# A change to a kernel

A Trainium2 kernel in raw Bass. Each change is traced through the code before it is run; then its result is given, and at the end why.

## The inputs

The reference program's inputs, by name, type and shape:

~~~text
x: float32 [8, 128, 512]
ctx_4096: float32 [8, 128, 512]
fside_Bx32xSxS2_0: float32 [8, 32, 128, 128]
mask_BxSxS2_bk0: bool [8, 128, 128]
L0_attn_up_w: float32 [128, 512]
L0_attn_gate_w: float32 [128, 512]
L0_attn_local_point: float32 [128]
L0_attn_local_approx_output: float32 [512, 128]
L0_attn_fuse_weight: float32 [512, 128, 6]
L0_attn_discount_factor: float32 [6]
L0_attn_ffn_gate_w: float32 [1248, 512]
L0_attn_ffn_up_w: float32 [1248, 512]
L0_attn_ffn_down_w: float32 [512, 1248]
L0_xattn_Wq: float32 [512, 4096]
L0_xattn_Wk: float32 [512, 4096]
L0_xattn_Wv: float32 [512, 4096]
L0_xattn_Wo: float32 [4096, 512]
L0_ffn_W_org: float32 [512, 512]
L0_ffn_lora_down: float32 [8, 512, 64]
L0_ffn_lora_up: float32 [8, 64, 512]
L0_ffn_lora_keys: float32 [8, 128]
L0_ffn_Wq: float32 [128, 512]
L1_attn_qkv_w: float32 [12288, 512]
L1_attn_out_w: float32 [512, 4096]
L1_attn_gate_w: float32 [4096, 512]
L1_attn_norm_w: float32 [4096]
L1_xattn_Wq: float32 [512, 512]
L1_xattn_Wk: float32 [512, 128]
L1_xattn_Wv: float32 [512, 128]
L1_xattn_Wo: float32 [512, 512]
L1_ffn_weight_q3: int8 [8192, 12]
L1_ffn_weight_norm: float32 [8192, 1]
L1_ffn_bias: float32 [512]
~~~

## The kernel

This version passes the check below. Parts that the changes do not touch are left out, as marked.

~~~python
import numpy as np
import concourse.bass as bass
from concourse import mybir
from contextlib import ExitStack
FP32 = mybir.dt.float32
F32R = mybir.dt.float32r
I32 = mybir.dt.int32
U8 = mybir.dt.uint8
ACT = mybir.ActivationFunctionType
ALU = mybir.AluOpType
AX = mybir.AxisListType
P = 128
# ... lines 13 to 21 left out
HG = 16
# ... lines 23 to 26 left out
PJ_PER = dict(ln=B, taylor=4, ffn=FG * 8, l0x=HG * 16, l0f=8, l1a=HG * 20, l1xv=4, l1x=4 * KC, l1f=4)
PJ_ORDER = ["ln0", "taylor", "ffn", "ln1", "l0x", "ln2", "l0f", "ln3", "l1a", "l1xv", "ln4", "l1x", "l1f", "ln5"]
OU_PER = dict(taylor=B, ffn=FG * B, l0x=HG * B, l0f=2 * B, l1a=HG * B, l1x=B, l1f=B)
OU_ORDER = ["taylor", "ffn", "l0x", "l0f", "l1a", "l1x", "l1f"]
CONSTS_IN = ["identity", "local_point", "discount", "bias", "lora_keys", "lora_wq", "expert_rows", "norm_w",
             "one", "block_mask", "q3", "q3_norm"]
FFN_STEPS = [("F", 0), ("F", 1), ("O", 0), ("F", 2), ("O", 1), ("F", 3), ("O", 2), ("O", 3)]
L0X_STEPS = [("T", 0), ("F", 0), ("V", 0), ("T", 1), ("F", 1), ("O", 0), ("V", 1), ("T", 2), ("F", 2), ("O", 1),
             ("V", 2), ("T", 3), ("F", 3), ("O", 2), ("V", 3), ("F", 4), ("S", 0), ("O", 3), ("F", 5), ("F", 6),
             ("F", 7)]
L1A_STEPS = [("F", 0), ("V", 0), ("F", 1), ("O", 0), ("V", 1), ("F", 2), ("O", 1), ("V", 2), ("F", 3), ("O", 2),
             ("V", 3), ("F", 4), ("O", 3), ("F", 5), ("S", 0), ("F", 6), ("F", 7), ("F", 8), ("F", 9)]
def halves(engine, groups, half, tail=True):
    last = groups - 1
    half((0, 0), None)
    with engine.Fori(0, last) as i:
        half((i, 1), (i, 0))
        half((i + 1, 0), (i, 1))
    half((last, 1), (last, 0))
    if tail:
        half(None, (last, 1))
def pairs(engine, pair):
    pair(0, True, False)
    with engine.Fori(1, B // 2 - 1) as i:
        pair(i, False, False)
    pair(B // 2 - 1, False, True)
def starts(order, per):
    at, out = 0, {}
    for name in order:
        out[name] = at
        at += per["ln" if name[:2] == "ln" else name]
    return out
PJ = starts(PJ_ORDER, PJ_PER)
HI = starts(PJ_ORDER, {k: v if k in ("ln", "l1x", "l1f") else 2 if k == "l1xv" else 0 for k, v in PJ_PER.items()})
OU = starts(OU_ORDER, OU_PER)
SC = dict(l0x=0, l1a=HG * B, l1x=2 * HG * B)
PV = dict(l0x=0, l1a=HG * B, l1x=2 * HG * B)
TP = dict(l0x=0, l1x=HG * B)
SLOT = dict(
    taylor=[0] * 5,
    ffn=[1, 1, 1],
    l0x=[1 + FG, 1 + FG, 1 + FG, 1],
    l0f=[1 + FG + HG, 1 + FG + HG, 1 + FG + HG, 1 + HG, 1],
    l0f_up=2 + FG + HG,
    l1a=[3 + FG + HG, 2 + FG + HG, 2 + FG + HG, 2 + HG, 2],
    l1x=[3 + FG + 2 * HG, 2 + FG + 2 * HG, 2 + FG + 2 * HG, 2 + 2 * HG, 2 + HG],
    l1x_o=[3 + FG + 2 * HG, 3 + FG + 2 * HG],
)
def build(nc, a):
    ctx = ExitStack()
    with ctx:
        def sb(name, shape, dt=FP32):
            return ctx.enter_context(nc.sbuf_tensor(name, shape, dt))
        def psum(name):
            return ctx.enter_context(nc.psum_tensor(name, [P, 512], FP32))
        def sem(name):
            return ctx.enter_context(nc.semaphore(name))
        RAW = sb("raw", [P, NSLOT, PIECE])
        WH = sb("w_hi", [P, NSLOT, PIECE], F32R)
        WL = sb("w_lo", [P, NSLOT, PIECE], F32R)
        X = sb("x", [P, B, D])
        XTH = sb("xt_hi", [P, KC, T], F32R)
        XTL = sb("xt_lo", [P, KC, T], F32R)
        CH = sb("ctx_hi", [P, KC, T], F32R)
        CL = sb("ctx_lo", [P, KC, T], F32R)
        NA = 3840
        with ExitStack() as shared:
            QK = shared.enter_context(nc.sbuf_tensor("queries_keys", [P, 4, 512], FP32))
            VT = shared.enter_context(nc.sbuf_tensor("values", [P, HB, 256], FP32))
            TA = shared.enter_context(nc.sbuf_tensor("probs_turned", [P, 2, 256], FP32))
        AH = sb("act_hi", [P, NA], F32R)
        with ExitStack() as shared:
            SQ = shared.enter_context(nc.sbuf_tensor("sumsq", [P, B, 256], FP32))
            G = shared.enter_context(nc.sbuf_tensor("gate", [P, 2, 512], FP32))
        AL = sb("act_lo", [P, NA], F32R)
        with ExitStack() as shared:
            FS = shared.enter_context(nc.sbuf_tensor("side", [P, 2, HB, 2, S], FP32))
        KXH = sb("keys_hi", [P, 2, 512], F32R)
        KXL = sb("keys_lo", [P, 2, 512], F32R)
        with ExitStack() as shared:
            M = shared.enter_context(nc.sbuf_tensor("mask_bias", [P, B, S], FP32))
            MI = shared.enter_context(nc.sbuf_tensor("mask_int", [P, B, S // 4], I32))
# ... lines 109 to 116 stand in the diff
        DT = sb("decay", [P, 256])
        IDN = sb("identity", [P, P])
        BIAS = sb("bias", [P, D])
        Q3 = sb("q3_packed", [P, 4, 16 * 3], I32)
        QN = sb("q3_norm", [P, 4, 16])
        QT = sb("q3_tmp", [P, 4, 64], I32)
        QU = sb("q3_tmp2", [P, 4, 64], I32)
        QN2 = sb("q3_norm2", [P, 64])
        ST = sb("bn_stats", [P, B, 6])
        MV = sb("bn_mean_var", [P, B, 2])
        VE = sb("var_eps", [P, B])
        SD = sb("std", [P, B])
        RS = sb("rstd", [P, B])
        LP = sb("local_point", [P, 1])
        DC = sb("discount", [P, 6])
        CE = sb("coef_exp", [P, 6])
        MX = sb("row_max", [P, 4, 4])
        NM = sb("neg_max", [P, 4, 4])
        SU = sb("row_sum", [P, 4, 2])
        SM = sb("row_sum_min", [P, 2])
        RC = sb("row_recip", [P, 4 * GQ])
        KEYS = sb("lora_keys", [P, E])
        LQ = sb("lora_wq", [P, KC, P])
        SEL = sb("expert_rows", [E, KC, P])
        XM = sb("x_sum", [P, KC, B])
        XM2 = sb("x_sum_lo", [P, KC, B])
        XM3 = sb("x_sum_all", [P, KC, B])
        LQT = sb("lora_q", [P, B])
        LS = sb("lora_exp", [B, E])
        LSM = sb("lora_stats", [B, 4])
        LCO = sb("lora_coef", [B, E])
        LCT = sb("lora_coef_t", [E, B])
        LCR = sb("lora_coef_rows", [P, KC, B])
        NW = sb("norm_w", [P, 2 * HG])
        ONE = sb("one", [P, 1])
        BM = sb("block_mask", [P, GQ])
        SS = sb("mean_sq", [P, B])
        SSD = sb("mean_sq_std", [P, B])
        YR = sb("y_scale", [P, B])
        pj = [psum("pj0"), psum("pj1")]
        sc = [psum("sc0"), psum("sc1")]
        tp = psum("tp")
        pv = psum("pv")
        ou = [psum("ou0"), psum("ou1")]
        consts_in, x_in, fs_in, mask_in = sem("consts_in"), sem("x_in"), [sem("fs_in0"), sem("fs_in1")], sem("mask_in")
        dt_in, out_done = sem("dt_in"), sem("out_done")
        w_in = [sem(f"w_in{s}") for s in range(NSLOT)]
        ta_used = sem("ta_used")
        w_hi = [sem(f"w_hi{s}") for s in range(NSLOT)]
        w_ready = [sem(f"w_ready{s}") for s in range(NSLOT)]
        dve_gate = sem("dve_gate")
        c_in, c_hi, c_ready = [sem("c_in0"), sem("c_in1")], sem("c_hi"), sem("c_ready")
        passed = sem("passed")
        ln_stat, ln_aggr, ln_var, ln_std, ln_rstd, ln_x = (sem(n) for n in
            ("ln_stat", "ln_aggr", "ln_var", "ln_std", "ln_rstd", "ln_x"))
        pj_full, pj_hi, pj_done = sem("pj_full"), sem("pj_hi"), sem("pj_done")
        ou_full, x_done = sem("ou_full"), sem("x_done")
        sc_full, sc_done = sem("sc_full"), sem("sc_done")
        tp_full, pt_hi, tp_done = sem("tp_full"), sem("pt_hi"), sem("tp_done")
        pv_full, ct_hi, pv_done = sem("pv_full"), sem("ct_hi"), sem("pv_done")
        ce_ready, ta_d, ta_k, ta_t, ta_hi, ta_lo = (sem(n) for n in
            ("ce_ready", "ta_d", "ta_k", "ta_t", "ta_hi", "ta_lo"))
        ff_sg, ff_hi, ff_lo = (sem(n) for n in ("ff_sg", "ff_hi", "ff_lo"))
        m_ready, fm_ready = sem("m_ready"), [sem("fm_ready0"), sem("fm_ready1")]
        sx_nm, sx_exp, sx_sm, sx_rc, sx_pn = (sem(n) for n in ("sx_nm", "sx_exp", "sx_sm", "sx_rc", "sx_pn"))
        lf_sum, lf_pe, lf_v, lf_a, lf_hi, lf_lo = (sem(n) for n in
            ("lf_sum", "lf_pe", "lf_v", "lf_a", "lf_hi", "lf_lo"))
        la_ssq = sem("la_ssq")
        y_zero, la_sg, la_gt, la_sqa, la_gfhi, la_gflo = (
            sem(n) for n in ("y_zero", "la_sg", "la_gt", "la_sqa", "la_gfhi", "la_gflo"))
        la_ss, la_v, la_a, la_y = sem("la_ss"), sem("la_v"), sem("la_a"), sem("la_y")
        pads_zero, pad_ready, on_done, lx_pn = (sem(n) for n in ("pads_zero", "pad_ready", "on_done", "lx_pn"))
        kr_full, kr_hi, kr_lo, kx_ready, lx_sum, lx_nm, lx_exp, lx_rc, lx_on = (sem(n) for n in
            ("kr_full", "kr_hi", "kr_lo", "kx_ready", "lx_sum", "lx_nm", "lx_exp", "lx_rc", "lx_on"))
        dq, w_deq, bias_added = sem("dq"), sem("w_deq"), sem("bias_added")
        def f32(ap):
            return ap.bitcast(FP32)
        def wslot(t, s, cols):
            return t[:, s, :].rearrange("p (c n) -> p c n", n=cols)
        def wpair(t, slots, c, cols):
            return wslot(t, slots[c // 2], cols)[:, c % 2, :]
        def heads_of(which, h, j):
# ... lines 199 to 219 left out
        def part(t, j):
# ... lines 221 to 229 left out
        block = ctx.enter_context(nc.Block())
        CONSTS = [IDN[:], LP[:], DC[:], BIAS[:], KEYS[:], LQ[:], SEL[:], NW[:], ONE[:], BM[:], Q3[:], QN[:]]
        @block.sync
        def _(sp):
            def load(s, k, src):
                if not isinstance(k, int) or k > 0:
# ... lines 236 to 248 left out
            sp.dma_start(MI[:], a["mask"]).then_inc(mask_in, 16)
# ... lines 250 to 260 left out
            with sp.Fori(0, HG) as i:
# ... lines 262 to 270 left out
            with sp.Fori(0, HG) as i:
# ... lines 272 to 277 left out
            for n, s in enumerate(WO_SLOTS):
# ... lines 279 to 284 left out
        def _(pool):
# ... lines 286 to 316 left out
            def add_masks(i):
                for hf in range(2):
                    pool.wait_ge(fs_in[hf], i * 16 + 16)
                    for h in range(2):
                        pool.tensor_tensor(FS[:, hf, :, h, :], FS[:, hf, :, h, :], M[:, hf * HB:(hf + 1) * HB, :],
                                           ALU.add).then_inc(fm_ready[hf], 1)
            for s, ahead in enumerate((6, 4, 0)):
# ... lines 324 to 326 left out
            with pool.Fori(1, HG) as i:
# ... lines 328 to 343 left out
            with pool.Fori(1, HG) as i:
                for s in (1, 2, 3, 0, 4):
                    split_lo(s, i + SLOT["l1a"][s])
            def both_heads(hf):
                at = slice(hf * HB, (hf + 1) * HB)
                pool.wait_ge(la_sqa, (HG - 1) * B + (hf + 1) * HB + 2)
                pool.tensor_tensor(SQ[:, at, 0:S], SQ[:, at, 0:S], SQ[:, at, S:2 * S], ALU.add).then_inc(la_ssq, 1)
# ... lines 351 to 357 left out
            for n, pads in enumerate(PADS):
# ... lines 359 to 366 left out
            def pair(i, first, last):
# ... lines 368 to 373 left out
                def block_keys(n, part):
                    t, kx = ((CH, KXH), (CL, KXL))[part]
                    if part == 0:
# ... lines 377 to 399 left out
        def _(pe):
# ... lines 401 to 405 left out
            def pj_free(n):
                if not isinstance(n, int) or n >= 2:
                    pe.wait_ge(pj_done, n - 1)
            def ou_free(n):
                if not isinstance(n, int) or n >= 2:
# ... lines 411 to 484 left out
            def l0x_half(now, before):
                for kind, n in L0X_STEPS:
                    if kind in "FS" and now:
                        i, hf = now
                    elif kind in "TVO" and before:
# ... lines 490 to 498 left out
                    elif kind == "F":
# ... lines 500 to 502 left out
                    elif kind == "S":
# ... lines 504 to 510 left out
                    elif kind == "T":
                        pe.wait_ge(sx_pn, t + 1)
                        pe.wait_ge(tp_done, t + 2)
                        for h in range(2):
                            last = pe.transpose(turned_probs(n)[:, h * S:(h + 1) * S],
                                                part(PR, n)[:, h * S:(h + 1) * S], IDN[:])
                        last.then_inc(tp_full, 1)
                    elif kind == "V":
# ... lines 519 to 536 left out
            halves(pe, HG, l0x_half)
# ... lines 538 to 580 left out
            def l1a_step(now, before, kind, n):
                if now if kind in "FS" else before:
# ... lines 583 to 592 left out
                    elif kind == "F":
# ... lines 594 to 596 left out
                    elif kind == "S":
# ... lines 598 to 604 left out
                    elif kind == "V":
# ... lines 606 to 609 left out
                        for h in range(2):
                            last = pe.matmul(pv[:, h * S:(h + 1) * S], VT[:, n, h * S:(h + 1) * S],
                                             part(PR, n)[:, h * S:(h + 1) * S], start=True, stop=True)
# ... lines 613 to 623 left out
            halves(pe, HG, l1a_half, tail=False)
# ... lines 625 to 640 left out
            def tail(kind, n):
                for k, m in L1A_STEPS:
                    if (k, m) == (kind, n):
                        l1a_step(None, (HG - 1, 1), kind, n)
# ... lines 645 to 671 left out
            pe.wait_ge(pv_done, PV["l1a"] + HG * B + 1)
# ... lines 673 to 682 left out
            def pair(i, first, last):
# ... lines 684 to 729 left out
                for m in range(16):
# ... lines 731 to 738 left out
                    if m == 12:
                        if first:
                            for n, s in enumerate(WO_SLOTS):
# ... lines 742 to 767 left out
        def _(act):
# ... lines 769 to 814 left out
            def l0x_half(now, before):
                for kind, n in L0X_STEPS:
                    if kind in "FS" and now:
                        i, hf = now
                    elif kind in "TVO" and before:
# ... lines 820 to 823 left out
                    def exps(j):
                        act.wait_ge(sx_nm, i * B + (hf * HB + j + 9))
                        for h in range(2):
                            p = part(PR, j)[:, h * S:(h + 1) * S]
# ... lines 828 to 841 left out
                    elif kind == "O":
# ... lines 843 to 845 left out
                    elif kind == "S":
                        exps(0)
                        exps(1)
                    elif kind == "T":
# ... lines 850 to 855 left out
            halves(act, HG, l0x_half)
# ... lines 857 to 872 left out
            def l1a_step(now, before, kind, n):
                if now if kind in "FS" else before:
# ... lines 875 to 883 left out
                    elif kind == "F":
                        m, bank = nth(PJ["l1a"], i, 20, hf * 10 + n)
                        act.wait_ge(pj_full, m + 1)
                        if n in (4, 5):
                            if not isinstance(i, int) or i or hf:
# ... lines 889 to 897 left out
                    elif kind == "V":
# ... lines 899 to 904 left out
            halves(act, HG, l1a_half, tail=False)
# ... lines 906 to 916 left out
            for n in range(HB):
                l1a_step(None, (HG - 1, 1), "V", n)
                l1a_step(None, (HG - 1, 1), "O", n)
# ... lines 920 to 935 left out
            for n, s in enumerate(WO_SLOTS):
# ... lines 937 to 950 left out
                    act.wait_ge(tp_full, n + 1)
                    act.wait_ge(pv_full, i * 16 + (PV["l1x"] + m - 1))
                    act.activation(AH[:, PT1 + bank * 512:PT1 + (bank + 1) * 512], tp[:], ACT.Copy).then_inc(pt_hi, 1)
                def heads(bb):
                    act.wait_ge(pv_full, i * 16 + (PV["l1x"] + 8 * bb + 8))
                    act.wait_ge(ou_full, i * 2 + (OU["l1x"] + bb))
                    act.activation(AH[:, ON1:ON1 + 512], (pv, ou[1])[bb % 2][:], ACT.Copy).then_inc(lx_on, 1)
                if first:
                    for c in range(KC):
                        queries(c)
                    exps(0)
                for m in range(16):
                    if not (last and m == 15):
                        exps(m + 1)
                    if m == 0 and not first:
                        queries(3)
                    if m in (10, 12, 14) and not last:
                        queries(KC + (m - 10) // 2)
                    if not (first and m == 0):
                        turned_hi(m - 1)
                    if m == 2 and not first:
                        heads(-1)
                    if m == 10:
                        heads(0)
                if last:
                    turned_hi(15)
                    heads(1)
            pairs(act, pair)
            for c in range(KC):
                fill = nth(PJ["l1f"], 0, 0, c)
                hi(fill, wpair(WH, L1F_SLOTS, c, 512), pj[fill[1]][:])
            layer_norm(5)
        @block.vector
        def _(dve):
            def lo(fill, hi_at, dst, src, hi_part, scale=None):
                dve.wait_ge(pj_hi, hi_at + 1)
                if scale is None:
                    dve.tensor_tensor(dst, src, f32(hi_part), ALU.subtract).then_inc(pj_done, 1)
                else:
                    dve.scalar_tensor_tensor(dst, src, scale, f32(hi_part), ALU.mult, ALU.subtract).then_inc(pj_done, 1)
            def add_output(n, bank, dst):
                dve.wait_ge(ou_full, n + 1)
                dve.tensor_tensor(dst, dst, ou[bank][:], ALU.add).then_inc(x_done, 1)
            def add_output_b(n, bank, b):
                add_output(n, bank, X[:, b, :])
            def add_last(n, bank, b):
                add_output(n, bank, X[:, b, :])
                dve.wait_ge(x_done, n + 1)
                dve.bn_stats(ST[:, b, :], X[:, b, :]).then_inc(ln_stat, 1)
            def layer_norm(l):
                if l:
                    dve.wait_ge(x_done, OU[{1: "l0x", 2: "l0f", 3: "l1a", 5: "l1f"}[l]])
                if l == 0:
                    for b in range(B):
                        dve.bn_stats(ST[:, b, :], X[:, b, :]).then_inc(ln_stat, 1)
                deviation(l)
                normed(l)
            def deviation(l):
                dve.wait_ge(ln_stat, B * (l + 1))
                for b in range(B):
                    last = dve.bn_aggr(MV[:, b, :], ST[:, b, :])
                last.then_inc(ln_aggr, 1)
                dve.wait_ge(ln_aggr, l + 1)
                dve.tensor_scalar(VE[:], MV[:, :, 1], EPS, None, ALU.add).then_inc(ln_var, 1)
            def normed(l, between=None):
                dve.wait_ge(ln_std, l + 1)
                dve.reciprocal(RS[:], SD[:]).then_inc(ln_rstd, 1)
                dve.wait_ge(ln_rstd, l + 1)
                def turned(b):
                    n, bank = nth(PJ[f"ln{l}"], 0, 0, b)
                    at = (slice(None), slice(None), slice(b * S, (b + 1) * S))
                    lo((n, bank), HI[f"ln{l}"] + b, XTL[at], pj[bank][:].rearrange("p (c s) -> p c s", c=KC), XTH[at])
                for b in range(B):
                    if b >= 2:
                        dve.wait_ge(pj_full, PJ[f"ln{l}"] + b - 1)
                    dve.tensor_scalar(PR[:, b % 2, :], X[:, b, :], MV[:, b, 0:1], RS[:, b:b + 1],
                                      ALU.subtract, ALU.mult).then_inc(ln_x, 1)
                    if b == 1 and between:
                        between()
                    if b >= 2:
# ... lines 1031 to 1064 stand in the diff
                dve.wait_ge(w_deq, 3 * part + 2)
                dve.tensor_tensor(wg, wg, norm[:, g].unsqueeze(2).broadcast_to((P, 16, 32)), ALU.subtract).then_inc(w_deq, 1)
            dve.sem_inc(sc_done, 2)
            dve.sem_inc(tp_done, 2)
            dve.sem_inc(pv_done, 1)
            dve.sem_inc(sx_nm, B)
            dve.sem_inc(la_sqa, 2)
            dve.sem_inc(on_done, 1)
            dve.wait_ge(x_in, 32)
            dve.wait_ge(ce_ready, 1)
            layer_norm(0)
            def taylor_outputs(hf):
                for b in range(HB):
                    dve.wait_ge(ou_full, OU["taylor"] + hf * HB + b + 1)
                    xb = X[:, hf * HB + b, :]
                    dve.tensor_tensor(xb, xb, taylor_banks[hf][b][:], ALU.add).then_inc(x_done, 1)
            for hf in range(2):
                up, delta, keep = TY[0], TY[1], TY[2]
                n0, bank0 = nth(PJ["taylor"], 0, 0, 2 * hf)
                dve.wait_ge(pj_full, n0 + 1)
                if hf:
                    dve.wait_ge(ta_lo, TAYLOR)
                dve.tensor_copy(up, pj[bank0][:]).then_inc(ta_t, 1)
                dve.wait_ge(pj_full, n0 + 2)
                dve.wait_ge(ta_t, hf * TAYLOR + 1)
                dve.tensor_scalar(delta, pj[1 - bank0][:], LP[:], None, ALU.subtract).then_inc(ta_d, 1)
                dve.wait_ge(ta_d, hf + 1)
                dve.tensor_scalar(keep, delta, -2.5, None, ALU.is_ge).then_inc(pj_done, 1)
                dve.wait_ge(pj_done, n0 + 1)
                dve.scalar_tensor_tensor(keep, delta, 2.5, keep, ALU.is_le, ALU.mult).then_inc(pj_done, 1)
                if hf:
                    taylor_outputs(0)
                for m in range(TAYLOR):
                    if m + 1 < TAYLOR:
                        src, dst = TY[3 * (m % 2)], TY[3 * ((m + 1) % 2)]
                        dve.wait_ge(ta_t, hf * TAYLOR + m + 1)
                        if hf * TAYLOR + m:
                            dve.wait_ge(ta_lo, hf * TAYLOR + m)
                        if m + 1 == 5:
                            dve.tensor_tensor(dst, src, delta, ALU.mult).then_inc(ta_k, 1)
                            dve.wait_ge(ta_k, hf + 1)
                            dve.tensor_tensor(dst, dst, keep, ALU.mult).then_inc(ta_t, 1)
                        else:
                            dve.tensor_tensor(dst, src, delta, ALU.mult).then_inc(ta_t, 1)
                    dve.wait_ge(ta_hi, hf * TAYLOR + m + 1)
                    if m:
                        dve.scalar_tensor_tensor(grp(AL, m), TY[3 * (m % 2)], CE[:, m - 1:m], f32(grp(AH, m)),
                                                 ALU.mult, ALU.subtract).then_inc(ta_lo, 1)
                    else:
                        dve.tensor_tensor(grp(AL, m), TY[0], f32(grp(AH, m)), ALU.subtract).then_inc(ta_lo, 1)
                if hf:
                    taylor_outputs(1)
            def ffn_half(now, before):
                def chunk_lo(i, hf, j):
                    dve.wait_ge(ff_hi, i * 4 + (2 * hf + j + 1))
                    g = 2 * hf + j
                    dve.tensor_tensor(grp(AL, g), HF[j], f32(grp(AH, g)), ALU.subtract).then_inc(ff_lo, 1)
                for kind, f in FFN_STEPS:
                    if kind == "F" and now:
                        i, hf = now
                        j = f // 2
                        n, bank = nth(PJ["ffn"], i, 8, hf * 4 + f)
                        if f % 2 == 0:
                            dve.wait_ge(ff_sg, i * 4 + (2 * hf + j + 1))
                            dve.wait_ge(pj_done, n)
                            dve.tensor_tensor(HF[j], pj[bank][:], SG, ALU.mult).then_inc(pj_done, 1)
                            if j:
                                chunk_lo(i, hf, 0)
                        else:
                            dve.wait_ge(pj_full, n + 1)
                            dve.wait_ge(pj_done, n)
                            dve.tensor_tensor(HF[j], HF[j], pj[bank][:], ALU.mult).then_inc(pj_done, 1)
                    if kind == "O" and before:
                        if now and f == 2:
                            chunk_lo(*now, 1)
                        i, hf = before
                        m, bank = nth(OU["ffn"], i, B, hf * HB + f)
                        (add_last if isinstance(i, int) and i == FG - 1 else add_output_b)(m, bank, hf * HB + f)
                if now and not before:
                    chunk_lo(*now, 1)
            halves(dve, FG, ffn_half)
            dve.wait_ge(mask_in, 16)
# ... lines 1147 to 1153 stand in the diff
                    dve.wait_ge(fm_ready[hf], i * 2 + 2)
                    dve.wait_ge(sc_full, i * B + (hf * HB + 2 * (j // 2) + 2))
                    dve.sem_inc(dve_gate, 1)
                    for h in range(2):
                        last = dve.tensor_tensor_reduce(
                            out=part(PR, j)[:, h * S:(h + 1) * S], in0=score(j)[:, h * S:(h + 1) * S],
                            in1=FS[:, hf, j, h, :], scale=1.0, scalar=-3e38, op0=ALU.add, op1=ALU.max,
                            accum_out=MX[:, j, h:h + 1])
                    last.then_inc(sc_done, 1)
                    dve.wait_ge(sc_done, t + 3)
                    dve.tensor_scalar(NM[:, j, 0:2], MX[:, j, 0:2], -1.0, MASKED / 10,
                                      ALU.mult, ALU.min).then_inc(sx_nm, 1)
                def normalise(i, hf, j):
                    t = i * B + (hf * HB + j)
                    dve.wait_ge(sx_exp, t + 1)
                    dve.tensor_scalar(SM[:], SU[:, j, :], 1e-30, None, ALU.max).then_inc(sx_sm, 1)
                    dve.wait_ge(sx_sm, t + 1)
                    dve.reciprocal(RC[:, 0:2], SM[:]).then_inc(sx_rc, 1)
                    dve.wait_ge(sx_rc, t + 1)
                    p = part(PR, j).rearrange("p (h s) -> p h s", h=2)
                    dve.tensor_tensor(p, p, RC[:, 0:2].unsqueeze(2).broadcast_to((P, 2, S)), ALU.mult).then_inc(sx_pn, 1)
                for kind, n in L0X_STEPS:
                    if kind in "FS" and now:
                        i, hf = now
                    elif kind in "TVO" and before:
                        i, hf = before
                        t = i * B + (hf * HB + n)
                    else:
                        continue
                    if kind == "F":
                        if n in (5, 6):
                            biased_max(i, hf, n - 3)
                    elif kind == "S":
                        biased_max(i, hf, 0)
                        biased_max(i, hf, 1)
                        normalise(i, hf, 0)
                    elif kind == "T":
                        if n + 1 < HB:
                            normalise(i, hf, n + 1)
                    elif kind == "V":
                        dve.wait_ge(ct_hi, t + 1)
                        dve.tensor_tensor(tile_b(AL), pv[:, 0:256], f32(tile_b(AH)), ALU.subtract).then_inc(pv_done, 1)
                    else:
                        m, bank = nth(OU["l0x"], i, B, hf * HB + n)
                        (add_last if isinstance(i, int) and i == HG - 1 else add_output_b)(m, bank, hf * HB + n)
            halves(dve, HG, l0x_half)
            dve.wait_ge(pj_done, PJ["ln2"])
            layer_norm(2)
            dve.wait_ge(pj_done, PJ["ln2"] + B)
            for dst, t in ((XM, XTH), (XM2, XTL)):
                dve.tensor_reduce(dst[:].rearrange("p c b -> p (c b)"),
                                  f32(t[:]).rearrange("p c (b s) -> p (c b) s", b=B), axis=AX.X, op=ALU.add).then_inc(lf_sum, 1)
            dve.wait_ge(lf_sum, 2)
            dve.tensor_tensor(XM3[:], XM[:], XM2[:], ALU.add).then_inc(lf_sum, 1)
            for b in range(B):
                n, bank = nth(OU["l0f"], 0, 0, b)
                add_output(n, bank, X[:, b, :])
            dve.wait_ge(lf_pe, 1)
            dve.tensor_scalar(LQT[:], sc[0][:, 0:B], 1.0 / S, None, ALU.mult).then_inc(lf_v, 1)
            dve.wait_ge(lf_pe, 2)
            dve.tensor_reduce(LSM[:, 0:1], sc[1][0:B, 0:E], axis=AX.X, op=ALU.max).then_inc(lf_v, 1)
            dve.wait_ge(lf_v, 2)
            dve.tensor_scalar(LSM[:, 1:2], LSM[:, 0:1], -P ** -0.5, None, ALU.mult).then_inc(lf_v, 1)
            dve.wait_ge(lf_a, 1)
            dve.reciprocal(LSM[:, 3:4], LSM[:, 2:3]).then_inc(lf_v, 1)
            dve.wait_ge(lf_v, 4)
            dve.tensor_scalar(LCO[:], LS[:], LSM[:, 3:4], None, ALU.mult).then_inc(lf_v, 1)
            dve.wait_ge(lf_pe, 3)
            dve.tensor_copy(LCT[:], sc[0][0:E, 0:B]).then_inc(lf_v, 1)
            dve.wait_ge(lf_pe, 4)
            dve.tensor_copy(LCR[:].rearrange("p c b -> p (c b)"), sc[1][:, 0:KC * B]).then_inc(lf_v, 1)
            dve.wait_ge(lf_v, 7)
            for hf in range(2):
                for e in range(KC):
                    n, bank = nth(PJ["l0f"], 0, 0, hf * 4 + e)
                    dve.wait_ge(pj_full, n + 1)
                    dve.tensor_tensor(TY[bank].rearrange("p (b s) -> p b s", b=HB),
                                      pj[bank][:].rearrange("p (b s) -> p b s", b=HB),
                                      LCR[:, e, hf * HB:(hf + 1) * HB].unsqueeze(2).broadcast_to((P, HB, S)),
                                      ALU.mult).then_inc(pj_done, 1)
                    dve.wait_ge(lf_hi, hf * 4 + e + 1)
                    dve.tensor_tensor(grp(AL, e), TY[bank], f32(grp(AH, e)), ALU.subtract).then_inc(lf_lo, 1)
                for b in range(HB):
                    n, bank = nth(OU["l0f"], 0, 0, B + hf * HB + b)
                    add_last(n, bank, hf * HB + b)
            layer_norm(3)
            def l1a_half(now, before):
                for kind, n in L1A_STEPS:
                    l1a_step(now, before, kind, n)
                if not before:
                    dve.wait_ge(y_zero, 2)
            def l1a_step(now, before, kind, n):
                def decayed(i, hf, j):
                    t = i * B + (hf * HB + j)
                    if hf == 0 and j == 0:
                        dve.wait_ge(dt_in, i * 16 + 16)
                    dve.wait_ge(sc_full, i * B + (SC["l1a"] + hf * HB + 2 * (j // 2) + 2))
                    dve.tensor_tensor(part(PR, j), score(j), DT[:], ALU.mult).then_inc(sc_done, 1)
                if now if kind in "FS" else before:
                    if kind in "FS":
                        i, hf = now
                    else:
                        i, hf = before
                        t = i * B + (hf * HB + n)
                    if kind == "F":
                        m, bank = nth(PJ["l1a"], i, 20, hf * 10 + n)
                        dve.wait_ge(la_sg, m + (1 - PJ["l1a"]))
                        if n in (4, 5):
                            g = G[:, n - 4, :]
                            dve.tensor_scalar(g, g, NW[:, bass.ds(i * 2 + (n - 4), 1)], None, ALU.mult).then_inc(pj_done, 1)
                        else:
                            x = n if n < 4 else n - 2
                            dst = QK[:, n, :] if n < 4 else VT[:, n - 6, :]
                            w = dst.shape[1]
# ... lines 1268 to 1273 stand in the diff
                    elif kind == "V":
                        bank, b = n % 2, hf * HB + n
                        dve.wait_ge(pv_full, t + (PV["l1a"] + 1))
                        dve.tensor_tensor(GT[bank].rearrange("p (h s) -> p h s", h=2),
                                          pv[:, 0:256].rearrange("p (h s) -> p h s", h=2),
                                          G[:, :, n * S:(n + 1) * S], ALU.mult).then_inc(la_gt, 1)
                        dve.wait_ge(la_gfhi, t + 1)
                        dve.tensor_tensor(tile_b(AL), GT[bank], f32(tile_b(AH)), ALU.subtract).then_inc(la_gflo, 1)
                        dve.wait_ge(pv_done, t + (PV["l1a"] + 2))
                        dve.tensor_tensor(SQ[:, b, :], SQ[:, b, :], SQT[bank], ALU.add).then_inc(la_sqa, 1)
                    else:
                        m, bank = nth(OU["l1a"], i, B, hf * HB + n)
                        add_output(m, bank, Y[:, hf * HB + n, :])
            halves(dve, HG, l1a_half, tail=False)
            def mean_square(hf):
                at = slice(hf * HB, (hf + 1) * HB)
                dve.wait_ge(la_ss, hf + 1)
                dve.tensor_scalar(SS[:, at], tp[:, at], 1.0 / (2 * HG * P), EPS, ALU.mult, ALU.add).then_inc(la_v, 1)
            def scaled(hf):
                at = slice(hf * HB, (hf + 1) * HB)
                dve.wait_ge(la_a, hf + 1)
                dve.reciprocal(YR[:, at], SSD[:, at]).then_inc(la_v, 1)
            def add_scaled(b):
                dve.wait_ge(la_v, 2 * (b // HB) + 2)
                dve.scalar_tensor_tensor(X[:, b, :], Y[:, b, :], YR[:, b:b + 1], X[:, b, :],
                                         ALU.mult, ALU.add).then_inc(la_y, 1)
            def stats(b):
                dve.wait_ge(la_y, b + 1)
                dve.bn_stats(ST[:, b, :], X[:, b, :]).then_inc(ln_stat, 1)
            for n in range(HB):
                l1a_step(None, (HG - 1, 1), "V", n)
                if n == 1:
                    mean_square(0)
                    scaled(0)
                if n >= 2:
                    for b in (2 * n - 4, 2 * n - 3):
                        add_scaled(b)
                l1a_step(None, (HG - 1, 1), "O", n)
            for b in range(HB):
                stats(b)
            mean_square(1)
            scaled(1)
            for b in range(HB, B):
                add_scaled(b)
            for b in range(HB, B):
                stats(b)
            deviation(4)
            def keys_lo(hf):
                at = slice(hf * HALF, (hf + 1) * HALF)
                for m, bank in enumerate(key_banks[hf]):
                    dve.wait_ge(kr_hi, hf * KC + m + 1)
                    dve.tensor_tensor(CL[:, m, at], bank[:], f32(CH[:, m, at]), ALU.subtract).then_inc(kr_lo, 1)
            for f in range(2):
                fill = nth(PJ["l1xv"], 0, 0, 2 + f)
                at = slice(V1 + f * HALF, V1 + (f + 1) * HALF)
                lo(fill, HI["l1xv"] + f, AL[:, at], pj[fill[1]][:], AH[:, at])
            normed(4, lambda: keys_lo(0))
            keys_lo(1)
            def pair(i, first, last):
                def queries(f):
                    fill = nth(PJ["l1x"], i, KC, f)
                    lo(fill, i * KC + (HI["l1x"] + f), q1(AL, f % KC), pj[fill[1]][:, 0:256], q1(AH, f % KC), HD ** -0.5)
                def row_max(m):
                    n, bank = nth(SC["l1x"], i, 16, m)
                    dve.wait_ge(sc_full, n + 1)
                    dve.tensor_reduce(NM[:, bank, :], sc[bank][:].rearrange("p (h s) -> p h s", h=GQ),
                                      axis=AX.X, op=ALU.max, negate=True).then_inc(lx_nm, 1)
                def row_recip(m):
                    dve.wait_ge(lx_exp, i * 16 + (m + 3))
                    at = slice(m % 2 * GQ, (m % 2 + 1) * GQ)
                    dve.tensor_reduce(SUMS[:, at], PR[:, m % 4, :].rearrange("p (h s) -> p h s", h=GQ),
                                      axis=AX.X, op=ALU.add).then_inc(lx_sum, 1)
                    dve.wait_ge(lx_sum, i * 16 + (m + 1))
                    dve.reciprocal(RC[:, m % 4 * GQ:(m % 4 + 1) * GQ], SUMS[:, at]).then_inc(lx_rc, 1)
                def turned_lo(m):
                    n, bank = nth(0, i, 16, m)
                    dve.wait_ge(pt_hi, n + 1)
                    at = slice(PT1 + bank * 512, PT1 + (bank + 1) * 512)
                    dve.tensor_tensor(AL[:, at], tp[:], f32(AH[:, at]), ALU.subtract).then_inc(tp_done, 1)
                def heads(bb):
# ... lines 1354 to 1356 left out
                def add(bb):
# ... lines 1358 to 1366 left out
                for m in range(16):
# ... lines 1368 to 1386 left out
                    if m == 6 and not first:
                        add(-1)
                    if m == 14:
                        add(0)
                if last:
# ... lines 1392 to 1394 left out
                    add(1)
# ... lines 1396 to 1400 left out
            for b in range(B):
                dve.tensor_tensor(X[:, b, :], X[:, b, :], BIAS[:], ALU.add).then_inc(bias_added, 1)
# ... lines 1403 to 1410 left out
def kernel(**inputs):
# ... lines 1412 to 1418 left out
    for m, t in enumerate(terms):
# ... lines 1420 to 1436 left out
    qkv = g[L1 + "qkv_w"].reshape(2 * HG, 3, P, D).transpose(1, 0, 2, 3).reshape(3, 2 * HG * P, D)
# ... lines 1438 to 1446 left out
    side = g["fside_Bx32xSxS2_0"].reshape(2, HB, HG, 2, S, S).transpose(2, 0, 4, 1, 3, 5).reshape(HG, 2, P, 1024)
# ... lines 1448 to 1452 left out
    decay = decay.reshape(HG, 2, P, S).transpose(0, 2, 1, 3).reshape(HG, P, 256)
    experts = (np.arange(E * R)[None, :] // R == np.arange(E)[:, None]).astype(np.float32)
    arrays = dict(
        x=g["x"], ctx_t=g["ctx_4096"].reshape(T, KC, P).transpose(1, 2, 0), side=side,
        mask=g["mask_BxSxS2_bk0"].view(np.int32).transpose(1, 0, 2),
# ... lines 1458 to 1462 left out
        norm_w=g[L1 + "norm_w"].reshape(2 * HG, P).T, one=np.ones((P, 1), np.float32),
# ... lines 1464 to 1476 left out
~~~

## The check

Each version is built for the chip and then run in the instruction-level simulator with its race detector on. The run must end, and the outputs must be finite and agree with the reference within bounds. A version can fail by a data race, a semaphore race, a deadlock, NaN or inf, wrong values, a read of memory that it has not written, or a refusal by the build. The simulator fills memory that was never written with NaN and refuses most reads of bytes that still belong to an earlier tile.

## Change 1, to the kernel above

~~~diff
--- before.py
+++ after.py
@@ -109,8 +109,7 @@
         with ExitStack() as shared:
             Y = shared.enter_context(nc.sbuf_tensor("y", [P, B, D], FP32))
         VP = sb("values_padded", [P, 2, PIECE], F32R)
-        with ExitStack() as shared:
-            QI = shared.enter_context(nc.sbuf_tensor("q3_int", [P, 4, 64, 3], I32))
+        QI = sb("q3_int", [P, 4, 64, 3], I32)
         W3 = sb("w3", [P, 2 * PIECE])
         W8 = sb("w3_bytes", [P, 2 * PIECE], U8)
         PR = sb("probs", [P, 4, 512])
@@ -1031,34 +1030,36 @@
                         turned(b - 2)
                 turned(B - 2)
                 turned(B - 1)
-            def unpack():
-                steps = [0]
-                def step(ins):
-                    steps[0] += 1
-                    ins.then_inc(dq, 1)
-                    dve.wait_ge(dq, steps[0])
-                SHR, SHL, AND, OR = ALU.logical_shift_right, ALU.logical_shift_left, ALU.bitwise_and, ALU.bitwise_or
-                step(dve.tensor_copy(QI[:], Q3[:].bitcast(U8).rearrange("p o (n k) -> p o n k", k=3)))
+            SHR, SHL, AND, OR = ALU.logical_shift_right, ALU.logical_shift_left, ALU.bitwise_and, ALU.bitwise_or
+            FIELDS = [((0, 0, 7),), ((0, 3, 7),), ((0, 6, 3), (1, 1, 2)), ((1, 1, 7),), ((1, 4, 7),),
+                      ((1, 7, 1), (2, 3, 1)), ((2, 2, 7),), ((2, 5, 7),)]
+            FIELD_END = [1 + sum(2 if len(f) == 1 else 4 for f in FIELDS[:v]) for v in range(9)]
+            def widen():
+                dve.tensor_copy(QI[:], Q3[:].bitcast(U8).rearrange("p o (n k) -> p o n k", k=3)).then_inc(dq, 1)
+                norm = QN[:].rearrange("p o g -> p (o g)")
+                dve.tensor_tensor(QN2[:], norm, norm, ALU.add)
+            def unpack(v):
+                n, field = FIELD_END[v], FIELDS[v]
                 byte = [QI[:, :, :, k] for k in range(3)]
-                fields = [((0, 0, 7),), ((0, 3, 7),), ((0, 6, 3), (1, 1, 2)), ((1, 1, 7),), ((1, 4, 7),),
-                          ((1, 7, 1), (2, 3, 1)), ((2, 2, 7),), ((2, 5, 7),)]
-                w = W8[:, :].rearrange("p (n v) -> p n v", v=8)
-                for v, field in enumerate(fields):
-                    k, shift, mask = field[0]
-                    step(dve.tensor_scalar(QT[:], byte[k], shift, mask, SHR, AND))
-                    if len(field) > 1:
-                        k, mask, shift = field[1]
-                        step(dve.tensor_scalar(QU[:], byte[k], mask, shift, AND, SHL))
-                        step(dve.tensor_tensor(QT[:], QT[:], QU[:], OR))
-                    step(dve.tensor_copy(w[:, :, v], QT[:].rearrange("p o n -> p (o n)")))
-                norm = QN[:].rearrange("p o g -> p (o g)")
-                step(dve.tensor_tensor(QN2[:], norm, norm, ALU.add))
+                k, shift, mask = field[0]
+                dve.wait_ge(dq, n)
+                dve.tensor_scalar(QT[:], byte[k], shift, mask, SHR, AND).then_inc(dq, 1)
+                if len(field) > 1:
+                    k, mask, shift = field[1]
+                    dve.tensor_scalar(QU[:], byte[k], mask, shift, AND, SHL).then_inc(dq, 1)
+                    dve.wait_ge(dq, n + 2)
+                    dve.tensor_tensor(QT[:], QT[:], QU[:], OR).then_inc(dq, 1)
+                dve.wait_ge(dq, FIELD_END[v + 1] - 1)
+                dve.tensor_copy(W8[:, :].rearrange("p (n v) -> p n v", v=8)[:, :, v],
+                                QT[:].rearrange("p o n -> p (o n)")).then_inc(dq, 1)
             def dequantise(part):
                 n = part * 512
                 at = slice(n, n + 512)
                 g = slice(n // 32, n // 32 + 16)
                 norm = QN[:].rearrange("p o g -> p (o g)")
                 wg = W3[:, at].rearrange("p (g n) -> p g n", n=32)
+                if part == 0:
+                    dve.wait_ge(dq, FIELD_END[8])
                 dve.tensor_scalar(W3[:, at], W8[:, at], 1.0 / 7.0, None, ALU.mult).then_inc(w_deq, 1)
                 dve.wait_ge(w_deq, 3 * part + 1)
                 dve.tensor_tensor(wg, wg, QN2[:, g].unsqueeze(2).broadcast_to((P, 16, 32)), ALU.mult).then_inc(w_deq, 1)
@@ -1147,7 +1148,6 @@
             dve.tensor_scalar(MF, MI[:].bitcast(U8).rearrange("p b s -> p (b s)"), -1.0, MASKED,
                               ALU.add, ALU.mult).then_inc(m_ready, 1)
             layer_norm(1)
-            unpack()
             def l0x_half(now, before):
                 def biased_max(i, hf, j):
                     t = i * B + (hf * HB + j)
@@ -1268,6 +1268,11 @@
                             dve.tensor_tensor(dst, F[:, x % 2, 0:w], pj[bank][:, 0:w], ALU.mult).then_inc(pj_done, 1)
                         if n in (6, 7):
                             decayed(i, hf, n - 4)
+                        if isinstance(i, int) and i == HG - 1:
+                            if n == 0:
+                                widen()
+                            elif n < 9:
+                                unpack(n - 1)
                     elif kind == "S":
                         decayed(i, hf, 0)
                         decayed(i, hf, 1)
~~~

### Trace

1. Hunks in order.
- Hunk 1: `QI` [P, 4, 64, 3] I32 leaves its temporary stack and becomes permanent, between `VP` and `W3`.
- Hunk 2: one `unpack()` becomes `widen()` (writes `QI`, `QN2`) and `unpack(v)` (`QT`, `QU`, `W8`), counted on `dq` through `FIELD_END`. `dequantise(0)` gains a wait on `dq`.
- Hunk 3: the `unpack()` call after `layer_norm(1)` goes.
- Hunk 4: in `l1a_step`, kind "F", integer `i == HG - 1`: n = 0 calls `widen()`, n = 1..8 call `unpack(0..7)`.

2. Sizes. `side` is reshaped to (HG, 2, P, 1024) from HB, 2, S columns. `score` halves are S wide in 256, so S = 128, HB = 4 and B = 8. `X[:, b, :]` is added to a whole 512-wide bank, so D = 512. `W8` viewed `(n v)` with v = 8 must give the 4*64 = 256 columns of `QT`, so 2*PIECE = 2048 and PIECE = 1024.

3. `FIELD_END`: single fields add 2 and double fields 4, giving 1, 3, 5, 9, 11, 13, 17, 19, 21.
- v = 0: wait 1, shift makes 2, wait 2, copy makes 3.
- v = 2: wait 5, `QT` 6, `QU` 7, wait 7, OR 8, wait 8, copy 9.
- v = 7: wait 19, shift 20, wait 20, copy 21.
- `dequantise(0)` waits for 21, which is reachable. All `dq` increments come from the vector engine, each next wait needing the full count so far. No deadlock or semaphore race.

4. How often do the calls run? `halves` passes `(i + 1, 0)` inside the loop with `i` a register, so `isinstance(i, int)` is false there. Outside it are `half((0, 0), None)` with i = 0, and `half((last, 1), (last, 0))`. Only the last has now = (15, 1). `L1A_STEPS` contains F 0..9, each once, so `widen` runs once and `unpack` runs for 0 to 7. The tail calls are only "V" and "O". The call count is right.

5. `QN2` is written with no increment; is it safe for `dequantise`? The Trainium skill, on VectorE, says an adjacent same-engine read-after-write can be stale, while an intervening DVE op removes it. Here many vector operations with waits on later `dq` counts follow, and the queue is strict FIFO. The wait for 21 is met by a much later instruction of that queue, so the value is complete.

6. `QT` reuse: `unpack(v + 1)` overwrites `QT` only after `dve.wait_ge(dq, n)`, where n includes the previous copy. `QU` at v = 5 is likewise after the OR of v = 2. Operand kinds are unchanged from the removed code, all in SBUF, so the vector engine takes them as before. `Q3` and `QN` are merely read later than before.

7. Space: growth is 4*64*3*4 = 3072 bytes. `NSLOT` is in a left-out line; slots 0..4 suggest 5. Then the bytes are RAW/WH/WL 61440, X 16384, four transposed buffers 65536, AH/AL 30720, KXH/KXL 8192, VP 8192, QI 3072, W3 8192, W8 2048 and PR 8192, which is 211968. DT through QN2 add 6912, giving 218880. The statistics, `LQ`, `SEL` and the small tensors add about 5.7 KB (E and GQ are not printed), giving about 224600. The active partition is 229376 bytes. The former sum, about 221500, is already above 208 KiB, so the scratch evidently is not deducted in full. It probably fits, though the exact builder limit is not printed.

8. Whose bytes does the permanent `QI` occupy? `Y` is allocated inside `with ExitStack() as shared:` and that stack closes before `VP = sb(...)`. Call the start of `Y` offset 0.
- `Y`: [P, 8, 512] FP32 = 16384 bytes, offsets 0..16384.
- `VP`: 2*1024*4 = 8192 bytes, offsets 0..8192.
- `QI` now: 8192..11264.
- `W3` now: 11264..19456.
The earlier `QI` also started at 8192, under `W3`, so this change does not move `QI`; it only shifts what follows. Each `Y[:, b, :]` is 2048 bytes, so `QI` covers all of `Y[:, 4, :]` and the first 1024 bytes of `Y[:, 5, :]`.

9. Is `Y` live when `QI` is written? Before the change `unpack()` ran ahead of l0x, before any l1a accumulation. Now `widen()` runs in the half with now = (15, 1), before = (15, 0). l1a output is gathered by `add_output(m, bank, Y[:, hf * HB + n, :])`, whose body is `dve.tensor_tensor(dst, dst, ou[bank][:], ALU.add)`. By then `Y[:, 4, :]` and `Y[:, 5, :]` hold the sums of head groups 0..14. The half's own "O" steps touch Y[0..3] only. The tail `l1a_step(None, (HG - 1, 1), "O", n)` adds group 15 to Y[4..7], and `add_scaled(b)` uses `Y[:, b, :]` for `X`. Nothing re-zeroes or restores Y[4] in between, as it is an accumulator. The overlap is a real loss.

10. What remains there? `QI` receives bytes 0..255 as int32. Read as fp32 these are subnormals, practically zero. So batch 4 wholly and half the columns of batch 5 keep only head group 15 of 16. The scale `YR` comes from `SQ`, which is intact, so the product is finite but most of the layer-1 attention is missing. No NaN arises.

11. Would a race be reported first? `widen` comes after the vector engine waited `ou_full` for Y[7] of (14, 1). The visible guard `ou_free(n)` holds fills n >= 2; its wait line is left out, but by the pattern of `pj_free` it needs `x_done` of the fill two earlier, so Y[4] and Y[5] adds had finished. Later, the tail adds come after `unpack(7)`, whose last copy waited on every `QI` read. Both directions look ordered, on one queue.

12. Does the reverse harm occur, `Y` damaging `QI` before use? The adds between F 0 and F 8 target Y[0..3], offsets 0..8192, which do not reach `QI`. `W8` starts at 19456, beyond `Y`. So the unpacked weights are right, and only `Y` suffers.

13. Weighing: the `dq` counts, call count and `QN2` hold. The certain fault is `widen()` overwriting live `Y` sums on every schedule. A build refusal for space, or a report of the overlap as a race or a foreign read, is less likely. The forecast is finite wrong values in batches 4 and 5.

Verdict before the run: it gives wrong values (chance of passing: 4 in 100).

### Result

The version read memory that it had not written, or went out of bounds.

~~~text
RuntimeError: Attempt to read data for sbuf tensor y (id: 26) accessed memory that's potentially conflicting with
  - q3_int (line 79, 
~~~

## Trying a fix

Steps 8 and 9 found this: reading `y` meets `q3_int`, whose bytes 8192..11264 lie inside `Y`. The cut message gives no partition or offset. `QI` needs bytes outside `Y`; behind `W3` it has 16384..19456, and `W3` returns to 8192..16384. `W8`, `QT`, `QU` and `QN2` lie outside `Y`.

~~~diff
--- before.py
+++ after.py
@@ -110,6 +110,6 @@
             Y = shared.enter_context(nc.sbuf_tensor("y", [P, B, D], FP32))
         VP = sb("values_padded", [P, 2, PIECE], F32R)
+        W3 = sb("w3", [P, 2 * PIECE])
         QI = sb("q3_int", [P, 4, 64, 3], I32)
-        W3 = sb("w3", [P, 2 * PIECE])
         W8 = sb("w3_bytes", [P, 2 * PIECE], U8)
         PR = sb("probs", [P, 4, 512])
~~~

`VP` and `W3` fill exactly the 16384 bytes of `Y`, as before the change, and `QI` starts behind them. The total is that of the failing version, which already built, and `W8` stays at 19456. No count or call moves. The remaining risk is a second fault in the late unpacking that the stopped run hid; steps 3 to 6 find its waits sound, so a pass is likely. Chance of passing: 92 in 100.

The patched version passed the check.

The pass confirms that `q3_int` is clear of `y` and that the late unpacking gives correct weights under the check; the patched version was not run on a chip. The patch cures the fault and gives up nothing of the change.

## Why change 1 failed

The rule that decides the case is the checker's: most reads of bytes that another tensor has taken since are refused. It comes from the check's description and the run's message. The first such read is likely the tail's "O" step with n = 0.

Before the change the order protected these lines: `unpack()` ran before l0x, long before `Y` accumulated.

On a chip the failing version would lose those sums too, by the code's addresses (not run).

The trace in hindsight. The wrong step is 13, which called "a report of the overlap as a race or a foreign read" less likely and forecast finite wrong values. Step 11 had asked only whether a race would be reported first and never tested the memory rule. The check's text states that the simulator "refuses most reads of bytes that still belong to an earlier tile", and the run shows that tensors laid over one another fall under such a refusal.

`add_output` expands to `dve.tensor_tensor(dst, dst, ou[bank][:], ALU.add)`, so `dst` is read while `QI` was the last writer of its bytes. The refusal stops the run at the first such read, before any output can be compared, and it follows from lines already quoted in step 9. The loss in step 10 describes what the arithmetic would give if the run went on (not run). The byte sums of step 7 up to 218880 and the `FIELD_END` values of step 3 hold on recounting. The patched version's pass bears out the findings of steps 3 to 6 on the waits under the check.

To carry over. When a write to a buffer laid over another tensor's released bytes is moved later, check what that tensor holds at the new time, byte range by byte range. If the old tensor is read afterwards, and has not itself been written on those bytes in between, expect this checker to refuse that read before any values are compared.
